# A change to a kernel

A Trainium2 kernel in raw Bass. Each change is traced through the code before it is run; then its result is given, and at the end why.

## The inputs

From the reference program:

~~~python
kernel_name = 'mk_seq_postln_d1_jaxref_r8_b1ae79'
_drawn_inputs = setup_inputs
def setup_inputs(seed: int=0):
    np.random.seed(seed)
    _w = jnp.asarray
    def _L0_attn_setup():
        import jax, jax.numpy as jnp
        import numpy as np
        D_MODEL = 256
        N_HEAD = 16
        HEAD_DIM = D_MODEL // N_HEAD
        SCALE = 1.0 / HEAD_DIM ** 0.5
        key = jax.random.key(seed)
        kx, kq, kk, kv, ko = jax.random.split(key, 5)
        std = 1.0 / np.sqrt(D_MODEL)
        return {'x': jax.random.normal(kx, (2, 256, D_MODEL), dtype=jnp.float32), 'w_q': jax.random.normal(kq, (D_MODEL, D_MODEL), dtype=jnp.float32) * std, 'w_k': jax.random.normal(kk, (D_MODEL, D_MODEL), dtype=jnp.float32) * std, 'w_v': jax.random.normal(kv, (D_MODEL, D_MODEL), dtype=jnp.float32) * std, 'w_o': jax.random.normal(ko, (D_MODEL, D_MODEL), dtype=jnp.float32) * std}
    _L0_attn_in = _L0_attn_setup()
    def _L0_ffn_setup():
        import math
        import jax, jax.numpy as jnp
        import numpy as np
        NUM_EXPERTS = 8
        TOP_K = 2
        CAP_FACTOR = 1.25
        D_MODEL = 256
        D_HIDDEN = 1024
        B, S = (4, 256)
        key = jax.random.key(seed)
        ks = jax.random.split(key, 6)
        x = jax.random.normal(ks[0], (B, S, D_MODEL), dtype=jnp.float32)
        gating_w = jax.random.normal(ks[1], (D_MODEL, NUM_EXPERTS), dtype=jnp.float32) * (1.0 / math.sqrt(D_MODEL))
        w1 = jax.random.normal(ks[2], (NUM_EXPERTS, D_MODEL, D_HIDDEN), dtype=jnp.float32) * (1.0 / math.sqrt(D_MODEL))
        b1 = jnp.zeros((NUM_EXPERTS, D_HIDDEN), dtype=jnp.float32)
        w2 = jax.random.normal(ks[3], (NUM_EXPERTS, D_HIDDEN, D_MODEL), dtype=jnp.float32) * (1.0 / math.sqrt(D_HIDDEN))
        b2 = jnp.zeros((NUM_EXPERTS, D_MODEL), dtype=jnp.float32)
        return {'x': x, 'gating_w': gating_w, 'w1': w1, 'b1': b1, 'w2': w2, 'b2': b2}
    _L0_ffn_in = _L0_ffn_setup()
    _d = {'L0_attn_x': _L0_attn_in['x'], 'L0_attn_w_q': _L0_attn_in['w_q'], 'L0_attn_w_k': _L0_attn_in['w_k'], 'L0_attn_w_v': _L0_attn_in['w_v'], 'L0_attn_w_o': _L0_attn_in['w_o'], 'L0_ffn_gating_w': _L0_ffn_in['gating_w'], 'L0_ffn_w1': _L0_ffn_in['w1'], 'L0_ffn_b1': _L0_ffn_in['b1'], 'L0_ffn_w2': _L0_ffn_in['w2'], 'L0_ffn_b2': _L0_ffn_in['b2']}
    _x0 = _d['L0_attn_x']
    _d['L0_attn_x'] = jax.random.normal(jax.random.fold_in(jax.random.key(seed), 1), (16, 256, 256), dtype=_x0.dtype)
    del _x0
    return _d
def setup_inputs(seed=0):
    import zlib
    import numpy as np
    out = dict(_drawn_inputs(seed))
    spreads = {'L0_ffn_b1': (0.0, 0.1), 'L0_ffn_b2': (0.0, 0.1)}
    factors = {}
    for name, (base, spread) in spreads.items():
        noise = np.random.default_rng([zlib.crc32(name.encode()), seed]).standard_normal(out[name].shape)
        drawn = base * np.exp(spread * noise) if base else spread * noise
        out[name] = jnp.asarray(drawn.astype(out[name].dtype))
    for name, factor in factors.items():
        out[name] = (out[name] * factor).astype(out[name].dtype)
    return out
~~~

## The kernel

This version passes the check below. Parts that the changes do not touch are left out, as marked.

~~~python
from contextlib import ExitStack
import concourse.bass as bass
from concourse import mybir
F32 = mybir.dt.float32
F32R = mybir.dt.float32r
BF16 = mybir.dt.bfloat16
I32 = mybir.dt.int32
U32 = mybir.dt.uint32
ALU = mybir.AluOpType
ACT = mybir.ActivationFunctionType
X = mybir.AxisListType.X
P = 128
EPS = 1e-5
PARTS = 2
GW = 128
HBUF = (0, 1, 0, 1, 2)
def wait_apart(engine, passed, *waits):
    for semaphore, value in waits:
        engine.wait_ge(semaphore, value)
    engine.sem_inc(passed, 1)
def build(nc, x_d, wq_d, wk_d, wv_d, wo_d, gw_d, w1_d, b1_d, w2_d, b2_d, out_d):
    NB, S, D = x_d.shape
    T = NB * S
    R = 16
    H = D // R
    NE, _, FF = w1_d.shape
    TOPK = 2
    CAP = -(-(T * TOPK * 5) // (NE * 4))
    SCALE = R ** -0.5
    QC = S // P
    DK = D // P
    HH = P // R
    FT = FF // P
    BLK = CAP // P
    NC = BLK // QC
    C = QC * P
# ... lines 37 to 45 left out
    def sem(name, ctx=top):
        return ctx.enter_context(nc.semaphore(name))
    def sb(name, shape, dt=F32, ctx=top):
        return ctx.enter_context(nc.sbuf_tensor(name, shape, dt))
    with top:
        wide = [top.enter_context(nc.psum_tensor(f"wide{i}", [P, 2, 512], F32)) for i in range(2)]
        single = [top.enter_context(nc.psum_tensor(f"bank{i}", [P, 512], F32)) for i in range(4)]
        banks = [w[:, i, :] for w in wide for i in range(2)] + [s[:, :] for s in single]
        ident = sb("ident", [P, P])
        b1T = sb("b1T", [P, NE * FT])
        w1_raw = sb("w1_raw", [P, DK, FF])
        w2_raw = sb("w2_raw", [P, FT, D])
        expo = sb("expo", [P, QC])
        w1_loaded, w2_loaded, b2_loaded = sem("w1_loaded"), sem("w2_loaded"), sem("b2_loaded")
        w1_hi_done, w1_lo_done, w2_hi_done, w2_lo_done = sem("w1_hi_done"), sem("w1_lo_done"), sem("w2_hi_done"), sem("w2_lo_done")
        list0_loaded, lists_loaded = sem("list0_loaded"), sem("lists_loaded")
        gathered = [sem(f"gathered{c}") for c in range(NC)]
        stack = [sb(f"stack{i}", [P, H // 2, 2, S], F32R) for i in range(3)]
        space = [t[:, :, :, :].rearrange("p u w t -> p (u w t)") for t in stack]
        w1_hi, w1_lo = (space[1][:, i * DK * FF:(i + 1) * DK * FF].rearrange("p (k f) -> p k f", k=DK) for i in range(2))
        w2_hi, w2_lo = (space[2][:, i * FT * D:(i + 1) * FT * D].rearrange("p (f d) -> p f d", f=FT) for i in range(2))
        rows = [space[0][:, c * QC * D:(c + 1) * QC * D].bitcast(F32).rearrange("p (r d) -> p r d", r=QC) for c in range(NC)]
        lists = space[0][:, NC * QC * D:NC * QC * D + NE * BLK * 2].bitcast(I32).rearrange("p (e j w) -> p e j w", e=NE, w=2)
        attention(nc, locals())
        experts(nc, locals())
def due(turn, offset, count):
    n, rest = divmod(turn - offset, 8)
    return n if rest == 0 and 0 <= n < count else None
# ... lines 74 to 76 left out
def attention(nc, g):
    (x_v, x1_v, acc_v, list_v, x1_d, acc_d, list_d) = (
        g["x_v"], g["x1_v"], g["acc_v"], g["list_v"], g["x1_d"], g["acc_d"], g["list_d"])
    NB, S, D, T, R, H = g["NB"], g["S"], g["D"], g["T"], g["R"], g["H"]
    QC, DK, HH, NE, FT, FF, CAP, BLK = g["QC"], g["DK"], g["HH"], g["NE"], g["FT"], g["FF"], g["CAP"], g["BLK"]
    SCALE, TRASH, TOPK = g["SCALE"], g["TRASH"], g["TOPK"]
    banks, wide, ident, b1T, expo = g["banks"], g["wide"], g["ident"], g["b1T"], g["expo"]
# ... lines 84 to 90 stand in the diff
    with ctx:
        def sem(name):
            return ctx.enter_context(nc.semaphore(name))
        def sb(name, shape, dt=F32):
            return ctx.enter_context(nc.sbuf_tensor(name, shape, dt))
# ... lines 96 to 107 stand in the diff
        ones_f = sb("ones_f", [2, PAIRS, S])
        tok = sb("tok", [P, QC])
        x_sb = [sb(f"x_sb{i}", [P, QC, D]) for i in range(XB)]
        xT_f = sb("xT_f", [P, DK, S])
        xT_hi = [sb(f"xT_hi{i}", [P, DK, S], F32R) for i in range(2)]
        xT_lo = [sb(f"xT_lo{i}", [P, DK, S], F32R) for i in range(2)]
# ... lines 114 to 122 left out
        rec = sb("rec", [P, QC, H])
        attn = sb("attn", [P, QC, D])
        aT_hi = sb("aT_hi", [P, DK, S], F32R)
        aT_lo = sb("aT_lo", [P, DK, S], F32R)
        y = sb("y", [P, QC, D])
        stats = sb("stats", [P, QC, 6])
        mv = sb("mv", [P, QC, 2])
        veps = sb("veps", [P, QC])
        rstd = sb("rstd", [P, QC])
# ... lines 132 to 140 stand in the diff
        hot = [sb(f"hot{i}", [P, QC, TOPK, NE]) for i in range(2)]
# ... lines 142 to 144 left out
        dmx = sb("dmx", [P, QC, NE])
        ex = [sb(f"ex{i}", [P, QC, NE]) for i in range(2)]
# ... lines 147 to 166 left out
        ident0, ident_ready, consts_ready, zeros_ready, filled, tok_done = (
            sem("ident0"), sem("ident_ready"), sem("consts_ready"), sem("zeros_ready"), sem("filled"), sem("tok_done"))
        w_loaded = [sem(f"w_loaded{w}") for w in range(4)]
        wT_ready, wT_hi_done, wT_lo_done = sem("wT_ready"), sem("wT_hi_done"), sem("wT_lo_done")
        b1_loaded, gate_loaded, b1T_ready, b1T_done, gate_done = (
            sem("b1_loaded"), sem("gate_loaded"), sem("b1T_ready"), sem("b1T_done"), sem("gate_done"))
        ones_ready, keys_ready, v_ones = sem("ones_ready"), sem("keys_ready"), sem("v_ones")
        x_loaded = [sem(f"x_loaded{i}") for i in range(XB)]
        xT_ready, xT_copied, xT_hi_done, xT_lo_done = sem("xT_ready"), sem("xT_copied"), sem("xT_hi_done"), sem("xT_lo_done")
        q_ready, q_hi_done, q_lo_done = sem("q_ready"), sem("q_hi_done"), sem("q_lo_done")
        k_ready, k_hi_done, k_lo_done = sem("k_ready"), sem("k_hi_done"), sem("k_lo_done")
        v_ready, v_done = sem("v_ready"), sem("v_done")
        stacked = [sem(f"stacked{i}") for i in range(SB)]
        s_ready, max_done = sem("s_ready"), sem("max_done")
        mT_ready, mT_hi_done, mT_lo_done, shift_in = sem("mT_ready"), sem("mT_hi_done"), sem("mT_lo_done"), sem("shift_in")
        st_ready, exp_done = sem("st_ready"), sem("exp_done")
        pv_ready, u_done = sem("pv_ready"), sem("u_done")
        uT_ready, rec_done, attn_done = sem("uT_ready"), sem("rec_done"), sem("attn_done")
        aT_ready, aT_hi_done, aT_lo_done = sem("aT_ready"), sem("aT_hi_done"), sem("aT_lo_done")
        o_ready, y_done, stats_done, mv_done = sem("o_ready"), sem("y_done"), sem("stats_done"), sem("mv_done")
# ... lines 187 to 194 stand in the diff
        z4_done, z2_done, p4_done, p2_done = sem("z4_done"), sem("z2_done"), sem("p4_done"), sem("p2_done")
# ... lines 196 to 200 left out
        listed = [sem(f"listed{i}") for i in range(4)]
# ... lines 202 to 212 stand in the diff
            return banks[i].rearrange("p (a b) -> p a b", **kw)
# ... lines 214 to 221 stand in the diff
            return SQ if i >= LEFT and i % 2 else SD
        block = ctx.enter_context(nc.Block())
        @block.sync
        def _(sp):
# ... lines 226 to 239 left out
            for turn in range(LAST + 1):
# ... lines 241 to 247 stand in the diff
                    sp.wait_ge(mT_hi_done, n + 1)
                    sp.wait_ge(mT_lo_done, n + 1)
                    for x in range(2):
                        row = HALF * x + KEYS
# ... lines 252 to 258 stand in the diff
                    sp.dma_start(acc_v[n], x1[n % 2][:, :, :]).then_inc(x1_stored[n % 2], 16)
# ... lines 260 to 292 left out
        def _(pool):
# ... lines 294 to 305 left out
            nc.gpsimd.iota(iota_e[:, :], pattern=[[1, NE]], base=0, channel_multiplier=0,
                           allow_small_or_imprecise_dtypes=True).then_inc(consts_ready, 1)
            nc.gpsimd.iota(tok[:, :], pattern=[[P, QC]], base=0, channel_multiplier=1,
                           allow_small_or_imprecise_dtypes=True).then_inc(tok_done, 1)
# ... lines 310 to 319 stand in the diff
                pool.wait_ge(destf_done, m)
                for c in range(QC):
                    ins = nc.gpsimd.tensor_tensor(pick[:, c], hot[m % 2][:, c], s[:, c, :].unsqueeze(1).to_broadcast([P, TOPK, NE]), ALU.mult)
# ... lines 323 to 358 left out
            def into_lists(m, c):
# ... lines 360 to 364 left out
                for k in range(TOPK):
                    nc.gpsimd.indirect_dma_start(
                        out=list_d, out_offset=bass.IndirectOffsetOnAxis(ap=dest[m % 4][:, c, k:k + 1], axis=0),
# ... lines 368 to 377 stand in the diff
                    nc.gpsimd.tensor_tensor(rstd[:, :], veps[:, :], expo[:, :], ALU.pow).then_inc(rstd_done, 1)
# ... lines 379 to 405 stand in the diff
                for c in range(QC):
                    m = due(turn, LIST + 1 + c, NB)
# ... lines 408 to 415 left out
        def _(act):
# ... lines 417 to 420 left out
            for w in range(4):
                act.wait_ge(wT_ready, w + 1)
                for c in range(DK):
                    ins = nc.scalar.activation(by_feature(wT_hi, w, c), from_bank(w, c), ACT.Copy)
# ... lines 425 to 435 stand in the diff
                    act.wait_ge(stacked[(n - 2) % SB], 96 * ((n - 2) // SB + 1))
                nc.scalar.activation(qk[n % 2][:, :, QK_HI[w], :], bank(BC, a=G), ACT.Copy).then_inc(done, 1)
            def u_copy(n, half):
                act.wait_ge(pv_ready, QUADS * n + 2 * half + 2)
# ... lines 440 to 445 stand in the diff
                    act.wait_ge(st_ready, i + 1)
                    if i >= 4:
# ... lines 448 to 469 stand in the diff
                    if n >= 1:
                        act.wait_ge(shift_in, 64 * n)
                    nc.scalar.activation(mT_hi[:, :], banks[BB][0:H, 0:S], ACT.Copy).then_inc(mT_hi_done, 1)
                m = due(turn, X1, NB)
# ... lines 474 to 480 stand in the diff
                                                   scale=rstd[:, c:c + 1])
                    ins.then_inc(x1_done, 1)
# ... lines 483 to 499 stand in the diff
# ... lines 500 to 521 left out
        def _(dve):
            nc.vector.memset(ones_f[:, :, :], 1.0).then_inc(ones_ready, 1)
            for w in range(4):
                dve.wait_ge(wT_hi_done, w + 1)
                for c in range(DK):
                    ins = nc.vector.tensor_tensor(by_feature(wT_lo, w, c), from_bank(w, c),
# ... lines 528 to 571 stand in the diff
                if m >= 2:
                    dve.wait_ge(base_done, min(m - 1, LTAIL))
# ... lines 574 to 591 left out
            def slots(m):
# ... lines 593 to 597 left out
                if m >= 2:
                    dve.wait_ge(pick_done, min(m - 1, LTAIL))
# ... lines 600 to 606 stand in the diff
                    nc.vector.tensor_tensor(pick_t[:, c], hot[m % 2][:, c], slot[m % 2][:, c, :].unsqueeze(1).to_broadcast([P, TOPK, NE]),
                                            ALU.mult).then_inc(last_done, 1)
# ... lines 609 to 624 left out
                nc.vector.tensor_tensor(it[:, :, :, 1].bitcast(F32), e[:, :, 0:TOPK], inv_t[:, :].unsqueeze(2).to_broadcast([P, QC, TOPK]),
                                        ALU.mult).then_inc(weight_done, 1)
# ... lines 627 to 632 stand in the diff
# ... lines 633 to 658 left out
# ... lines 659 to 674 stand in the diff
                    nc.vector.tensor_tensor(aT_lo[:, :, :], bank(BA, a=DK), aT_hi[:, :, :].bitcast(F32),
# ... lines 676 to 691 stand in the diff
# ... lines 692 to 701 left out
        def _(pe):
            pe.wait_ge(ident_ready, 1)
            for w in range(4):
# ... lines 705 to 710 left out
                if w == 0:
                    pe.wait_ge(x_loaded[0], 16)
                    for c in range(DK):
                        for r in range(QC):
# ... lines 715 to 722 stand in the diff
                return ins
            def split_pairs(l_hi, l_lo, r_hi, r_lo):
                return [p for c in range(DK) for p in ((l_hi(c), r_hi(c)), (l_hi(c), r_lo(c)), (l_lo(c), r_hi(c)))]
            def transpose4(bk, src):
                for c in range(DK):
                    for r in range(QC):
                        ins = nc.tensor.transpose(banks[bk][:, c * S + r * P:c * S + r * P + P], src[:, r, c * P:c * P + P], ident[:, :])
                return ins
            def by_feature_tile(w, n):
                hi, lo = xT_hi[n % 2], xT_lo[n % 2]
                for o in range(G):
                    ins = product(banks[BC][:, o * S:o * S + S], split_pairs(
                        lambda i: wT_hi[:, w, i, o * P:o * P + P], lambda i: wT_lo[:, w, i, o * P:o * P + P],
# ... lines 736 to 742 stand in the diff
                st, i = stack[n % SB], PAIRS * n + u
                if i == 0:
                    pe.wait_ge(b1T_done, 1)
                if u == 0:
# ... lines 747 to 752 stand in the diff
# ... lines 753 to 774 left out
# ... lines 775 to 781 stand in the diff
# ... lines 782 to 789 left out
            for turn in range(LAST + 1):
# ... lines 791 to 796 left out
# ... lines 797 to 807 stand in the diff
                    ins.then_inc(mT_ready, 1)
# ... lines 809 to 838 stand in the diff
                        pv(m, t)
# ... lines 840 to 846 stand in the diff
# ... lines 847 to 854 left out
                n = due(turn, K, NB)
                if n is not None:
# ... lines 857 to 902 stand in the diff
    NE, FT, D, DK, FF, C, BLK, NC, QC = g["NE"], g["FT"], g["D"], g["DK"], g["FF"], g["C"], g["BLK"], g["NC"], g["QC"]
    banks, ident, b1T, w1_raw, w2_raw = g["banks"], g["ident"], g["b1T"], g["w1_raw"], g["w2_raw"]
    w1_loaded, w2_loaded = g["w1_loaded"], g["w2_loaded"]
    T, out_d = g["T"], g["out_d"]
    GROUP = 4
    NG = T // P // GROUP
# ... lines 909 to 914 left out
    with ctx:
        def sem(name):
            return ctx.enter_context(nc.semaphore(name))
        def sb(name, shape, dt=F32):
            return ctx.enter_context(nc.sbuf_tensor(name, shape, dt))
# ... lines 920 to 934 left out
        mv = sb("mv2", [P, NG, GROUP, 2])
# ... lines 936 to 938 left out
        rstd = sb("rstd2", [P, NG, GROUP])
        shift = sb("shift2", [P, NG, GROUP])
        acc_loaded = [sem(f"acc_loaded{i}") for i in range(NG)]
        stats_done, mv_done, veps_done, nmean_done, rstd_done, shift_done, out_done, stored = (sem(n) for n in (
            "stats2_done", "mv2_done", "veps2_done", "nmean2_done", "rstd2_done", "shift2_done", "out_done", "out_stored"))
        minus_half_ready = sem("minus_half_ready")
        half_ready, half_biased = sem("half_ready"), sem("half_biased")
        z_ready, h_done, h_hi_done, h_lo_done = sem("z_ready"), sem("h_done"), sem("h_hi_done"), sem("h_lo_done")
        eo_ready, ob_done, ow_done = sem("eo_ready"), sem("ob_done"), sem("ow_done")
        added = [sem(f"added{c}") for c in range(NC)]
        BZ, BO, BT = (0, 1, 2, 3), (4, 5), (6, 7)
        def bank(i, **kw):
            return banks[i].rearrange("p (a b) -> p a b", **kw)
# ... lines 952 to 1204 left out
~~~

## The check

Each version is built for the chip and then run in the instruction-level simulator with its race detector on. The run must end, and the outputs must be finite and agree with the reference within bounds. A version can fail by a data race, a semaphore race, a deadlock, NaN or inf, wrong values, a read of memory that it has not written, or a refusal by the build. The simulator fills memory that was never written with NaN and refuses most reads of bytes that still belong to an earlier tile.

## Change 1, to the kernel above

~~~diff
--- before.py
+++ after.py
@@ -84,7 +84,7 @@
     G = H // HH
     QUADS = H // 4
     PAIRS = H // 2
-    XB, SB, VB = 7, 3, 3
+    XB, SB, VB, ZB = 7, 3, 3, 6
     HALF = P // 2
     KEYS = 3 * R
     ctx = ExitStack()
@@ -96,12 +96,12 @@
         tri = sb("tri", [P, P], BF16)
         ones = sb("ones", [P, P], BF16)
         w_raw = sb("w_raw", [P, 4, DK, D])
-        wT_hi = sb("wT_hi", [P, 4, DK, D], F32R)
-        wT_lo = sb("wT_lo", [P, 4, DK, D], F32R)
+        wT_hi = sb("wT_hi", [P, 4, DK, D + NE], F32R)
+        wT_lo = sb("wT_lo", [P, 4, DK, D + NE], F32R)
         b1_raw = sb("b1_raw", [NE * FT, P])
         gate_raw = sb("gate_raw", [P, DK, NE])
-        gate_hi = sb("gate_hi", [P, DK, GW // NE, NE], F32R)
-        gate_lo = sb("gate_lo", [P, DK, GW // NE, NE], F32R)
+        neg_ones = sb("neg_ones", [P, P])
+        neg_sum = sb("neg_sum", [P, NE])
         iota_e = sb("iota_e", [P, NE])
         fill = sb("fill", [P, NE, BLK, 2], I32)
         zrow = sb("zrow", [P, D])
@@ -132,9 +132,9 @@
         nmean = sb("nmean", [P, QC])
         shift = sb("shift", [P, QC])
         x1 = [sb(f"x1{i}", [P, QC, D]) for i in range(2)]
-        x1T_f = sb("x1T_f", [P, DK, S])
-        x1T_hi = sb("x1T_hi", [P, DK, S], F32R)
-        x1T_lo = sb("x1T_lo", [P, DK, S], F32R)
+        zx = [sb(f"zx{i}", [P, QC, NE]) for i in range(ZB)]
+        zy = sb("zy", [P, QC, NE])
+        lg = sb("lg", [P, QC, NE])
         mx = sb("mx", [P, QC, NE])
         ix = sb("ix", [P, QC, NE], U32)
         ixf = [sb(f"ixf{i}", [P, QC, TOPK]) for i in range(2)]
@@ -187,8 +187,9 @@
         veps_done, rstd_done, nmean_done, shift_done = sem("veps_done"), sem("rstd_done"), sem("nmean_done"), sem("shift_done")
         x1_done = sem("x1_done")
         x1_stored = [sem(f"x1_stored{i}") for i in range(2)]
-        x1T_ready, x1T_copied, x1T_hi_done, x1T_lo_done = sem("x1T_ready"), sem("x1T_copied"), sem("x1T_hi_done"), sem("x1T_lo_done")
-        lg_ready, mx_done, ix_done, ixf_done, hot_done = sem("lg_ready"), sem("mx_done"), sem("ix_done"), sem("ixf_done"), sem("hot_done")
+        zx_done = sem("zx_done")
+        wog_ready, wog_hi_done, wog_lo_done, neg_sum_done = sem("wog_ready"), sem("wog_hi_done"), sem("wog_lo_done"), sem("neg_sum_done")
+        zy_done, lg_done, mx_done, ix_done, ixf_done, hot_done = sem("zy_done"), sem("lg_done"), sem("mx_done"), sem("ix_done"), sem("ixf_done"), sem("hot_done")
         dmx_done, ex_done = sem("dmx_done"), sem("ex_done")
         mask_done, seen_mid, seen_done, pos_ready = sem("mask_done"), sem("seen_mid"), sem("seen_done"), sem("pos_ready")
         over_done, slot_done = sem("over_done"), sem("slot_done")
@@ -202,11 +203,12 @@
         SQ, SD = wide
         BU, BA, BB, BC = 4, 5, 6, 7
         XT, Q, K, V, ST_IN, S0, MT, ST0, PV0 = 0, 2, 4, 8, 7, 12, 20, 23, 25
-        UT, AT, O, LN, X1, X1T, LG, CH, POS, LIST = 35, 37, 38, 41, 45, 46, 49, 52, 54, 58
+        UT, AT, O, LN, LG, CH, EX, X1, POS, LIST = 35, 37, 38, 40, 41, 42, 45, 46, 46, 50
         LAST = 8 * (NB - 1) + LIST + 2
-        TAIL, LTAIL = NB - 2, NB - 4
+        LTAIL = NB - 4
         ALONE, LEFT = ST0 - S0, PAIRS * (NB - 1) + S0 - ST0 + PAIRS + 1
         WB = (4, 5, 6, 2)
+        HALVES = (BA, BB)
         Q_HI, K_LO, Q_LO, K_HI = range(4)
         QK_HI, QK_LO = (Q_HI, K_HI), (Q_LO, K_LO)
         def bank(i, **kw):
@@ -214,8 +216,11 @@
         def from_bank(w, c):
             t = banks[WB[w]][:, c * D:c * D + D]
             return t.rearrange("p (x h r) -> p x h r", h=HH // 2, r=R) if w < 2 else t
+        def gate_columns(t, w):
+            return t[:, w, :, D:D + NE]
         def by_feature(t, w, c):
-            return t[:, w, c].rearrange("p (x r h) -> p x h r", h=HH // 2, r=R) if w < 2 else t[:, w, c]
+            t = t[:, w, c, 0:D]
+            return t.rearrange("p (x r h) -> p x h r", h=HH // 2, r=R) if w < 2 else t
         def score_banks(i):
             return SD if i < ALONE and i % 2 else SQ
         def shifted_banks(i):
@@ -241,7 +246,7 @@
                 n = due(turn, -14, NB)
                 if n is not None:
                     if n >= XB:
-                        sp.wait_ge(y_done, n - XB + 1)
+                        sp.wait_ge(y_done, QC * (n - XB + 1))
                     load_x(n)
                 n = due(turn, MT + 1, NB)
                 if n is not None:
@@ -252,7 +257,7 @@
                         for i, src in enumerate((mT_hi, mT_lo)):
                             sp.dma_start(stack[n % SB][row + i:row + i + 1, :, 0, :].bitcast(F32),
                                          src[PAIRS * x:PAIRS * (x + 1), :].bitcast(F32)).then_inc(shift_in, 16)
-                n = due(turn, X1T, NB)
+                n = due(turn, X1 + 1, NB)
                 if n is not None:
                     sp.wait_ge(x1_done, n + 1)
                     sp.dma_start(x1_v[n], x1[n % 2][:, :, :]).then_inc(x1_stored[n % 2], 16)
@@ -310,10 +315,11 @@
             nc.gpsimd.memset(expo[:, :], -0.5).then_inc(consts_ready, 1)
             nc.gpsimd.memset(minus_one[:, :], -1.0).then_inc(consts_ready, 1)
             nc.gpsimd.memset(seen[0][:, :], 0.0).then_inc(consts_ready, 1)
-            pool.wait_ge(consts_ready, 6)
+            nc.gpsimd.memset(neg_ones[:, :], -1.0).then_inc(consts_ready, 1)
+            pool.wait_ge(consts_ready, 7)
             def entries(m):
                 e, s, it = ex[m % 2], slot[m % 2], item[m % 4]
-                pool.wait_ge(ex_done, m + 1)
+                pool.wait_ge(ex_done, QC * (m + 1))
                 pool.wait_ge(den_done, m)
                 nc.gpsimd.tensor_tensor(z4[:, :, :], e[:, :, 0:4], e[:, :, 4:8], ALU.add).then_inc(z4_done, 1)
                 pool.wait_ge(slot_done, m + 1)
@@ -368,10 +374,22 @@
                         in_=item[m % 4][:, c, k, :], in_offset=None, bounds_check=NE * CAP - 1,
                         oob_is_err=False).then_inc(listed[m % 4], 16)
             for turn in range(LAST + 1):
+                n = due(turn, XT, NB)
+                if n is not None:
+                    pool.wait_ge(xT_copied, n + 1)
+                    if n >= 2:
+                        pool.wait_ge(v_ready, QC * (n - 1))
+                    nc.gpsimd.tensor_copy(xT_hi[n % 2][:, :, :], xT_f[:, :, :]).then_inc(xT_hi_done, 1)
+                n = due(turn, XT + 1, NB)
+                if n is not None:
+                    pool.wait_ge(xT_hi_done, n + 1)
+                    nc.gpsimd.tensor_tensor(xT_lo[n % 2][:, :, :], xT_f[:, :, :], xT_hi[n % 2][:, :, :].bitcast(F32),
+                                            ALU.subtract).then_inc(xT_lo_done, 1)
                 m = due(turn, LN + 1, NB)
                 if m is not None:
                     pool.wait_ge(mv_done, m + 1)
                     pool.wait_ge(x1_done, m)
+                    pool.wait_ge(ex_done, QC * m)
                     nc.gpsimd.tensor_scalar(veps[:, :], mv[:, :, 1], EPS, None, ALU.add).then_inc(veps_done, 1)
                     nc.gpsimd.tensor_scalar(nmean[:, :], mv[:, :, 0], -1.0, None, ALU.mult).then_inc(nmean_done, 1)
                     pool.wait_ge(veps_done, m + 1)
@@ -379,27 +397,6 @@
                     pool.wait_ge(nmean_done, m + 1)
                     pool.wait_ge(rstd_done, m + 1)
                     nc.gpsimd.tensor_tensor(shift[:, :], nmean[:, :], rstd[:, :], ALU.mult).then_inc(shift_done, 1)
-                n = due(turn, XT, NB)
-                if n is not None:
-                    pool.wait_ge(xT_copied, n + 1)
-                    if n >= 2:
-                        pool.wait_ge(v_ready, n - 1)
-                    nc.gpsimd.tensor_copy(xT_hi[n % 2][:, :, :], xT_f[:, :, :]).then_inc(xT_hi_done, 1)
-                n = due(turn, XT + 1, NB)
-                if n is not None:
-                    pool.wait_ge(xT_hi_done, n + 1)
-                    nc.gpsimd.tensor_tensor(xT_lo[n % 2][:, :, :], xT_f[:, :, :], xT_hi[n % 2][:, :, :].bitcast(F32),
-                                            ALU.subtract).then_inc(xT_lo_done, 1)
-                m = due(turn, X1T, TAIL)
-                if m is not None:
-                    pool.wait_ge(x1T_copied, m + 1)
-                    pool.wait_ge(lg_ready, m)
-                    nc.gpsimd.tensor_copy(x1T_hi[:, :, :], x1T_f[:, :, :]).then_inc(x1T_hi_done, 1)
-                m = due(turn, X1T + 1, TAIL)
-                if m is not None:
-                    pool.wait_ge(x1T_hi_done, m + 1)
-                    nc.gpsimd.tensor_tensor(x1T_lo[:, :, :], x1T_f[:, :, :], x1T_hi[:, :, :].bitcast(F32),
-                                            ALU.subtract).then_inc(x1T_lo_done, 1)
                 m = due(turn, LIST, LTAIL)
                 if m is not None:
                     entries(m)
@@ -425,11 +422,8 @@
                 ins.then_inc(wT_hi_done, 1)
                 if w == 0:
                     xT_copy(0)
-            act.wait_ge(b1T_ready, 1)
-            nc.scalar.activation(b1T[:, :], banks[0][:, 0:NE * FT], ACT.Copy).then_inc(b1T_done, 1)
             act.wait_ge(gate_loaded, 16)
-            nc.scalar.activation(gate_hi[:, :, :, :], gate_raw[:, :, :].unsqueeze(2).to_broadcast([P, DK, GW // NE, NE]),
-                                 ACT.Copy).then_inc(gate_done, 1)
+            nc.scalar.activation(gate_columns(wT_hi, 2), gate_raw[:, :, :], ACT.Copy).then_inc(gate_done, 1)
             def qk_hi(n, w, ready, done):
                 act.wait_ge(ready, n + 1)
                 if n >= 2:
@@ -440,6 +434,13 @@
                 act.wait_ge(uT_ready, n)
                 nc.scalar.activation(u_sb[:, 2 * half:2 * half + 2, :], bank(BU, a=2), ACT.Copy).then_inc(u_done, 1)
             for turn in range(LAST + 1):
+                if turn == K + 2:
+                    act.wait_ge(b1T_ready, 1)
+                    nc.scalar.activation(b1T[:, :], banks[0][:, 0:NE * FT], ACT.Copy).then_inc(b1T_done, 1)
+                    act.wait_ge(wog_ready, 1)
+                    nc.scalar.activation(gate_columns(wT_hi, 3), banks[3][:, 0:DK * NE].rearrange("p (c e) -> p c e", e=NE),
+                                         ACT.Copy).then_inc(wog_hi_done, 1)
+                    nc.scalar.activation(neg_sum[:, :], banks[3][:, DK * NE:DK * NE + NE], ACT.Copy).then_inc(neg_sum_done, 1)
                 p = pair_of(turn, ST0, NB)
                 if p is not None:
                     i = PAIRS * p[0] + p[1]
@@ -448,22 +449,26 @@
                         act.wait_ge(pv_ready, (i - 4) // 2 + 1)
                     nc.scalar.activation(probs[:, i % 4].rearrange("p x c t -> p x (c t)"), shifted_banks(i)[:, :, :], ACT.Exp,
                                          scale=SCALE).then_inc(exp_done, 1)
-                m = due(turn, CH + 1, NB)
+                m = due(turn, EX, NB)
                 if m is not None:
                     act.wait_ge(dmx_done, m + 1)
+                    act.wait_ge(rstd_done, m + 1)
                     if m >= 2:
                         act.wait_ge(weight_done, m - 1)
-                    nc.scalar.activation(ex[m % 2][:, :, :], dmx[:, :, :], ACT.Exp).then_inc(ex_done, 1)
-                n = due(turn, V + 1, NB)
-                if n is not None:
-                    act.wait_ge(v_ready, n + 1)
-                    if n >= VB:
-                        act.wait_ge(pv_ready, QUADS * (n - VB + 1))
                     for c in range(QC):
+                        nc.scalar.activation(ex[m % 2][:, c, :], dmx[:, c, :], ACT.Exp, scale=rstd[:, c:c + 1]).then_inc(ex_done, 1)
+                for c in range(QC):
+                    n = due(turn, V + 1 + c, NB)
+                    if n is not None:
+                        act.wait_ge(v_ready, QC * n + c + 1)
+                        if n >= VB:
+                            act.wait_ge(pv_ready, QUADS * (n - VB + 1))
+                        if n >= ZB:
+                            act.wait_ge(zy_done, QC * (n - ZB) + c + 1)
                         dst = v_aug[n % VB][:, c, :, 0:R].rearrange("p (h y) r -> p y h r", y=4)
-                        src = banks[BB][:, c * D:c * D + D].rearrange("p (y h r) -> p y h r", y=4, r=R)
-                        ins = nc.scalar.activation(dst, src, ACT.Copy)
-                    ins.then_inc(v_done, 1)
+                        src = banks[HALVES[c]][:, 0:D].rearrange("p (y h r) -> p y h r", y=4, r=R)
+                        nc.scalar.activation(dst, src, ACT.Copy).then_inc(v_done, 1)
+                        nc.scalar.activation(zx[n % ZB][:, c, :], banks[HALVES[c]][:, D:D + NE], ACT.Copy).then_inc(zx_done, 1)
                 n = due(turn, MT, NB)
                 if n is not None:
                     act.wait_ge(mT_ready, n + 1)
@@ -474,7 +479,6 @@
                 if m is not None:
                     act.wait_ge(shift_done, m + 1)
                     if m >= 2:
-                        act.wait_ge(x1T_ready, m - 1)
                         act.wait_ge(x1_stored[m % 2], 32 * (m // 2))
                     for c in range(QC):
                         ins = nc.scalar.activation(x1[m % 2][:, c, :], y[:, c, :], ACT.Identity, bias=shift[:, c:c + 1],
@@ -483,17 +487,8 @@
                 m = due(turn, AT, NB)
                 if m is not None:
                     act.wait_ge(aT_ready, m + 1)
-                    act.wait_ge(o_ready, m)
+                    act.wait_ge(o_ready, QC * m)
                     nc.scalar.activation(aT_hi[:, :, :], bank(BA, a=DK), ACT.Copy).then_inc(aT_hi_done, 1)
-                m = due(turn, X1T, NB)
-                if m is not None:
-                    act.wait_ge(x1T_ready, m + 1)
-                    act.wait_ge(x1T_lo_done, m)
-                    if m < TAIL:
-                        nc.scalar.activation(x1T_f[:, :, :], bank(BB, a=DK), ACT.Copy).then_inc(x1T_copied, 1)
-                    else:
-                        act.wait_ge(lg_ready, m)
-                        nc.scalar.activation(x1T_hi[:, :, :], bank(BB, a=DK), ACT.Copy).then_inc(x1T_hi_done, 1)
                 m = due(turn, PV0 + 2, NB)
                 if m is not None:
                     u_copy(m, 0)
@@ -528,44 +523,48 @@
                                                   by_feature(wT_hi, w, c).bitcast(F32), ALU.subtract)
                 ins.then_inc(wT_lo_done, 1)
             dve.wait_ge(gate_done, 1)
-            nc.vector.tensor_tensor(gate_lo[:, :, :, :], gate_raw[:, :, :].unsqueeze(2).to_broadcast([P, DK, GW // NE, NE]),
-                                    gate_hi[:, :, :, :].bitcast(F32), ALU.subtract).then_inc(gate_done, 1)
+            nc.vector.tensor_tensor(gate_columns(wT_lo, 2), gate_raw[:, :, :], gate_columns(wT_hi, 2).bitcast(F32),
+                                    ALU.subtract).then_inc(gate_done, 1)
             for i in range(VB):
                 nc.vector.memset(v_aug[i][:, :, :, R:2 * R], 1.0).then_inc(v_ones, 1)
-            dve.wait_ge(consts_ready, 6)
+            dve.wait_ge(consts_ready, 7)
             def qk_lo(n, w, hi_done, lo_done):
                 dve.wait_ge(hi_done, n + 1)
                 nc.vector.tensor_tensor(qk[n % 2][:, :, QK_LO[w], :], bank(BC, a=G),
                                         qk[n % 2][:, :, QK_HI[w], :].bitcast(F32), ALU.subtract).then_inc(lo_done, 1)
-            def heads_out(m):
+            def heads_out(m, c):
+                sums = banks[HALVES[1 - c]].rearrange("p (u r) -> p u r", r=32)[:, :, R]
                 dve.wait_ge(uT_ready, m + 1)
-                dve.wait_ge(attn_done, m)
-                for c in range(QC):
-                    sums = banks[(BA, BB)[c]].rearrange("p (u r) -> p u r", r=32)[:, :, R]
-                    nc.vector.reciprocal(rec[:, c, :], sums).then_inc(rec_done, 1)
+                dve.wait_ge(attn_done, QC * m)
+                nc.vector.reciprocal(rec[:, c, :], sums).then_inc(rec_done, 1)
                 dve.wait_ge(aT_ready, m)
-                for c in range(QC):
-                    dve.wait_ge(rec_done, QC * m + c + 1)
-                    dst = attn[:, c, :].rearrange("p (y h r) -> p h y r", y=4, r=R)
-                    src = banks[(BA, BB)[c]].rearrange("p (h y r) -> p h y r", y=4, r=32)[:, :, :, 0:R]
-                    rc = rec[:, c, :].rearrange("p (h y) -> p h y", y=4).unsqueeze(3).to_broadcast([P, 4, 4, R])
-                    ins = nc.vector.tensor_tensor(dst, src, rc, ALU.mult)
-                ins.then_inc(attn_done, 1)
+                dve.wait_ge(rec_done, QC * m + c + 1)
+                dst = attn[:, c, :].rearrange("p (h y r) -> p h y r", y=4, r=R)
+                src = banks[HALVES[1 - c]].rearrange("p (h y r) -> p h y r", y=4, r=32)[:, :, :, 0:R]
+                rc = rec[:, c, :].rearrange("p (h y) -> p h y", y=4).unsqueeze(3).to_broadcast([P, 4, 4, R])
+                nc.vector.tensor_tensor(dst, src, rc, ALU.mult).then_inc(attn_done, 1)
             def largest(m):
-                lg = banks[BA].rearrange("p (c e) -> p c e", e=GW)
-                dve.wait_ge(lg_ready, m + 1)
+                dve.wait_ge(mv_done, m + 1)
+                dve.wait_ge(zy_done, QC * (m + 1))
+                dve.wait_ge(ix_done, m)
+                if m == 0:
+                    dve.wait_ge(neg_sum_done, 1)
+                for c in range(QC):
+                    nc.vector.scalar_tensor_tensor(lg[:, c, :], neg_sum[:, :], mv[:, c, 0:1], zy[:, c, :],
+                                                   ALU.mult, ALU.add).then_inc(lg_done, 1)
                 dve.wait_ge(dmx_done, m)
                 for c in range(QC):
-                    ins = nc.vector.max(mx[:, c, :], lg[:, c, 0:NE])
+                    dve.wait_ge(lg_done, QC * m + c + 1)
+                    ins = nc.vector.max(mx[:, c, :], lg[:, c, :])
                 ins.then_inc(mx_done, 1)
                 dve.wait_ge(mx_done, m + 1)
                 dve.wait_ge(ixf_done, m)
                 for c in range(QC):
-                    ins = nc.vector.max_index(ix[:, c, :], mx[:, c, :], lg[:, c, 0:NE])
+                    ins = nc.vector.max_index(ix[:, c, :], mx[:, c, :], lg[:, c, :])
                 ins.then_inc(ix_done, 1)
             def chosen(m):
                 dve.wait_ge(mx_done, m + 1)
-                dve.wait_ge(ex_done, m)
+                dve.wait_ge(ex_done, QC * m)
                 nc.vector.tensor_tensor(dmx[:, :, :], mx[:, :, :], mx[:, :, 0:1].to_broadcast([P, QC, NE]),
                                         ALU.subtract).then_inc(dmx_done, 1)
                 dve.wait_ge(ix_done, m + 1)
@@ -600,7 +599,7 @@
                 nc.vector.tensor_tensor(slot[m % 2][:, :, :], pos, over[:, :, :], ALU.add).then_inc(slot_done, 1)
             def last_entries(m):
                 e, it = ex[m % 2], item[m % 4]
-                dve.wait_ge(ex_done, m + 1)
+                dve.wait_ge(ex_done, QC * (m + 1))
                 nc.vector.tensor_reduce(zsum_t[:, :], e[:, :, :], X, ALU.add).then_inc(last_done, 1)
                 dve.wait_ge(slot_done, m + 1)
                 for c in range(QC):
@@ -627,6 +626,10 @@
                 dve.wait_ge(token_done, m + 1)
                 nc.vector.tensor_scalar(tok[:, :], tok[:, :], float(S), None, ALU.add).then_inc(tok_done, 1)
             for turn in range(LAST + 1):
+                if turn == K + 2:
+                    dve.wait_ge(wog_hi_done, 1)
+                    nc.vector.tensor_tensor(gate_columns(wT_lo, 3), banks[3][:, 0:DK * NE].rearrange("p (c e) -> p c e", e=NE),
+                                            gate_columns(wT_hi, 3).bitcast(F32), ALU.subtract).then_inc(wog_lo_done, 1)
                 p = pair_of(turn, S0, NB)
                 if p is not None:
                     n, u = p
@@ -659,16 +662,18 @@
                 m = due(turn, LN, NB)
                 if m is not None:
                     for c in range(QC):
-                        dve.wait_ge(y_done, m + 1)
+                        dve.wait_ge(y_done, QC * m + c + 1)
                         nc.vector.bn_stats(stats[:, c, :], y[:, c, :]).then_inc(stats_done, 1)
                     dve.wait_ge(shift_done, m)
+                    dve.wait_ge(lg_done, QC * m)
                     for c in range(QC):
                         dve.wait_ge(stats_done, QC * m + c + 1)
                         ins = nc.vector.bn_aggr(mv[:, c, :], stats[:, c, :])
                     ins.then_inc(mv_done, 1)
-                m = due(turn, UT, NB)
-                if m is not None:
-                    heads_out(m)
+                for c in range(QC):
+                    m = due(turn, UT + c, NB)
+                    if m is not None:
+                        heads_out(m, c)
                 m = due(turn, AT, NB)
                 if m is not None:
                     dve.wait_ge(aT_hi_done, m + 1)
@@ -676,16 +681,15 @@
                                             ALU.subtract).then_inc(aT_lo_done, 1)
                 m = due(turn, O + 1, NB)
                 if m is not None:
-                    dve.wait_ge(o_ready, m + 1)
                     dve.wait_ge(x_loaded[m % XB], 16 * (m // XB + 1))
                     dve.wait_ge(x1_done, m)
-                    nc.vector.tensor_tensor(y[:, :, :], bank(BA, a=QC), x_sb[m % XB][:, :, :], ALU.add).then_inc(y_done, 1)
-                m = due(turn, X1T, NB)
-                if m is not None and m >= TAIL:
-                    dve.wait_ge(x1T_hi_done, m + 1)
-                    nc.vector.tensor_tensor(x1T_lo[:, :, :], bank(BB, a=DK), x1T_hi[:, :, :].bitcast(F32),
-                                            ALU.subtract).then_inc(x1T_lo_done, 1)
-                m = due(turn, LG + 1, NB)
+                    dve.wait_ge(zx_done, QC * (m + 1))
+                    dve.wait_ge(lg_done, QC * m)
+                    for c in range(QC):
+                        dve.wait_ge(o_ready, QC * m + c + 1)
+                        nc.vector.tensor_tensor(y[:, c, :], banks[HALVES[c]][:, 0:D], x_sb[m % XB][:, c, :], ALU.add).then_inc(y_done, 1)
+                        nc.vector.tensor_tensor(zy[:, c, :], banks[HALVES[c]][:, D:D + NE], zx[m % ZB][:, c, :], ALU.add).then_inc(zy_done, 1)
+                m = due(turn, LG, NB)
                 if m is not None:
                     largest(m)
             for i in range(PARTS):
@@ -715,8 +719,6 @@
                             ins = nc.tensor.transpose(banks[BC][:, c * S + r * P:c * S + r * P + P],
                                                       x_sb[0][:, r, c * P:c * P + P], ident[:, :])
                     ins.then_inc(xT_ready, 1)
-            pe.wait_ge(b1_loaded, 16)
-            nc.tensor.transpose(banks[0][:, 0:NE * FT], b1_raw[:, :], ident[0:NE * FT, 0:NE * FT]).then_inc(b1T_ready, 1)
             def product(out, pairs):
                 for i, (l, r) in enumerate(pairs):
                     ins = nc.tensor.matmul(out, l, r, start=(i == 0), stop=(i == len(pairs) - 1))
@@ -736,7 +738,7 @@
                         lambda i: hi[:, i, :], lambda i: lo[:, i, :]))
                 return ins
             def by_row_tile(bk, src_hi, src_lo, w, c):
-                return product(banks[bk][:, c * D:c * D + D], split_pairs(
+                return product(banks[bk][:, 0:D + NE], split_pairs(
                     lambda i: src_hi[:, i, c * P:c * P + P], lambda i: src_lo[:, i, c * P:c * P + P],
                     lambda i: wT_hi[:, w, i, :], lambda i: wT_lo[:, w, i, :]))
             def scores(n, u):
@@ -747,6 +749,8 @@
                     pe.wait_ge(stacked[n % SB], 96 * (n // SB + 1))
                 if i == 1:
                     pe.wait_ge(wT_lo_done, 4)
+                    pe.wait_ge(wog_lo_done, 1)
+                    pe.wait_ge(neg_sum_done, 1)
                 pe.wait_ge(max_done, max(i - 1, 0) if i < ALONE else i)
                 out = score_banks(i)
                 for c in range(QC):
@@ -775,7 +779,7 @@
             def pv(n, t):
                 pe.wait_ge(exp_done, PAIRS * n + 2 * t + 2)
                 if t == 0:
-                    pe.wait_ge(v_done, n + 1)
+                    pe.wait_ge(v_done, QC * (n + 1))
                     if n < VB:
                         pe.wait_ge(v_ones, n + 1)
                 if t % 2 == 0:
@@ -797,11 +801,13 @@
                 n = due(turn, MT, NB)
                 if n is not None:
                     pe.wait_ge(max_done, PAIRS * (n + 1))
-                    pe.wait_ge(v_done, min(n + 2, NB))
+                    pe.wait_ge(v_done, QC * min(n + 2, NB))
+                    pe.wait_ge(zx_done, QC * min(n + 2, NB))
                     if n >= 2:
-                        pe.wait_ge(attn_done, n - 1)
-                    if n >= 4:
-                        pe.wait_ge(x1T_copied, n - 3)
+                        pe.wait_ge(attn_done, QC * (n - 2) + 1)
+                    if n >= 3:
+                        pe.wait_ge(y_done, QC * (n - 2))
+                        pe.wait_ge(zy_done, QC * (n - 2))
                     for c in range(QC):
                         ins = nc.tensor.transpose(banks[BB][0:H, c * P:c * P + P],
                                                   negm[n % 2][:, c].rearrange("p x u -> p (x u)"), ident[:, :])
@@ -809,30 +815,20 @@
                 m = due(turn, UT, NB)
                 if m is not None:
                     pe.wait_ge(u_done, 2 * m + 2)
-                    pe.wait_ge(y_done, m)
-                    pe.wait_ge(v_done, min(m + 4, NB))
+                    pe.wait_ge(y_done, QC * m)
+                    pe.wait_ge(zy_done, QC * m)
+                    pe.wait_ge(v_done, QC * min(m + 4, NB))
+                    pe.wait_ge(zx_done, QC * min(m + 4, NB))
                     pe.wait_ge(mT_lo_done, min(m + 2, NB))
-                    if m >= 2:
-                        pe.wait_ge(x1T_copied, m - 1)
-                    if m >= 2:
-                        pe.wait_ge(ix_done, m - 1)
                     for c in range(QC):
                         for t in range(QUADS):
-                            ins = nc.tensor.transpose(banks[(BA, BB)[c]][:, t * P:t * P + P],
+                            ins = nc.tensor.transpose(banks[HALVES[1 - c]][:, t * P:t * P + P],
                                                       u_sb[:, t, c * P:c * P + P], ident[:, :])
                     ins.then_inc(uT_ready, 1)
                 m = due(turn, AT, NB)
                 if m is not None:
-                    pe.wait_ge(attn_done, m + 1)
+                    pe.wait_ge(attn_done, QC * (m + 1))
                     transpose4(BA, attn).then_inc(aT_ready, 1)
-                m = due(turn, X1T, NB)
-                if m is not None:
-                    pe.wait_ge(x1_done, m + 1)
-                    pe.wait_ge(mT_lo_done, min(m + 4, NB))
-                    pe.wait_ge(v_done, min(m + 5, NB))
-                    pe.wait_ge(attn_done, min(m + 2, NB))
-                    pe.wait_ge(x1T_lo_done, m)
-                    transpose4(BB, x1[m % 2]).then_inc(x1T_ready, 1)
                 for t in range(QUADS):
                     m = due(turn, PV0 + 2 * t, NB)
                     if m is not None:
@@ -840,7 +836,7 @@
                 m = due(turn, POS, NB)
                 if m is not None:
                     pe.wait_ge(seen_done, m + 1)
-                    pe.wait_ge(k_lo_done, min(m + 7, NB))
+                    pe.wait_ge(k_lo_done, min(m + 6, NB))
                     pe.wait_ge(slot_done, m)
                     for c in range(QC):
                         out = banks[BC][:, c * NE:c * NE + NE]
@@ -857,46 +853,49 @@
                     pe.wait_ge(q_lo_done, n + 1)
                     pe.wait_ge(wT_lo_done, 2)
                     by_feature_tile(1, n).then_inc(k_ready, 1)
-                n = due(turn, V, NB)
-                if n is not None:
-                    if n >= 2:
-                        pe.wait_ge(mT_lo_done, n - 1)
-                    if n >= 4:
-                        pe.wait_ge(attn_done, n - 3)
-                    if n >= 5:
-                        pe.wait_ge(x1T_copied, n - 4)
-                    pe.wait_ge(wT_lo_done, 3)
-                    by_row_tile(BB, xT_hi[n % 2], xT_lo[n % 2], 2, 0)
-                    by_row_tile(BB, xT_hi[n % 2], xT_lo[n % 2], 2, 1).then_inc(v_ready, 1)
-                m = due(turn, O, NB)
-                if m is not None:
-                    pe.wait_ge(aT_lo_done, m + 1)
-                    by_row_tile(BA, aT_hi, aT_lo, 3, 0)
-                m = due(turn, O + 1, NB)
-                if m is not None:
-                    by_row_tile(BA, aT_hi, aT_lo, 3, 1).then_inc(o_ready, 1)
-                for c in range(QC):
-                    m = due(turn, LG + c, NB)
+                if turn == K + 1:
+                    pe.wait_ge(b1_loaded, 16)
+                    nc.tensor.transpose(banks[0][:, 0:NE * FT], b1_raw[:, :], ident[0:NE * FT, 0:NE * FT]).then_inc(b1T_ready, 1)
+                    pe.wait_ge(gate_loaded, 16)
+                    pe.wait_ge(consts_ready, 7)
+                    for c in range(DK):
+                        for r in range(QC):
+                            nc.tensor.matmul(banks[3][:, c * NE:c * NE + NE], w_raw[:, 3, r, c * P:c * P + P], gate_raw[:, r, :],
+                                             start=(r == 0), stop=(r == QC - 1))
+                    for r in range(DK):
+                        ins = nc.tensor.matmul(banks[3][:, DK * NE:DK * NE + NE], neg_ones[:, :], gate_raw[:, r, :],
+                                               start=(r == 0), stop=(r == DK - 1))
+                    ins.then_inc(wog_ready, 1)
+                for c in range(QC):
+                    n = due(turn, V + c, NB)
+                    if n is not None:
+                        pe.wait_ge(v_done, QC * (n - 1) + c + 1 if n else 0)
+                        pe.wait_ge(zx_done, QC * (n - 1) + c + 1 if n else 0)
+                        if c == 1 and n >= 2:
+                            pe.wait_ge(mT_lo_done, n - 1)
+                        if n >= 4:
+                            pe.wait_ge(y_done, QC * (n - 4) + c + 1)
+                            pe.wait_ge(zy_done, QC * (n - 4) + c + 1)
+                        if c == 0:
+                            pe.wait_ge(wT_lo_done, 3)
+                            pe.wait_ge(gate_done, 2)
+                        by_row_tile(HALVES[c], xT_hi[n % 2], xT_lo[n % 2], 2, c).then_inc(v_ready, 1)
+                for c in range(QC):
+                    m = due(turn, O + c, NB)
                     if m is not None:
                         if c == 0:
-                            pe.wait_ge(x1T_lo_done, m + 1)
-                            pe.wait_ge(y_done, min(m + 2, NB))
-                            pe.wait_ge(ix_done, m)
-                            if m == 0:
-                                pe.wait_ge(gate_done, 2)
-                        ins = product(banks[BA][:, c * GW:c * GW + GW], split_pairs(
-                            lambda i: x1T_hi[:, i, c * P:c * P + P], lambda i: x1T_lo[:, i, c * P:c * P + P],
-                            lambda i: gate_hi[:, i, :, :].rearrange("p t e -> p (t e)"),
-                            lambda i: gate_lo[:, i, :, :].rearrange("p t e -> p (t e)")))
-                        if c == QC - 1:
-                            ins.then_inc(lg_ready, 1)
+                            pe.wait_ge(aT_lo_done, m + 1)
+                            pe.wait_ge(wog_lo_done, 1)
+                        else:
+                            pe.wait_ge(mT_lo_done, min(m + 3, NB))
+                        by_row_tile(HALVES[c], aT_hi, aT_lo, 3, c).then_inc(o_ready, 1)
                 n = due(turn, XT, NB)
                 if n is not None and n > 0:
                     pe.wait_ge(x_loaded[n % XB], 16 * (n // XB + 1))
                     if n >= 1:
                         pe.wait_ge(k_lo_done, n)
-                    if n >= 7:
-                        pe.wait_ge(slot_done, n - 6)
+                    if n >= 6:
+                        pe.wait_ge(slot_done, n - 5)
                     transpose4(BC, x_sb[n % XB]).then_inc(xT_ready, 1)
 def experts(nc, g):
     x1_d, acc_d, list_v, w1_d, w2_d, b2_d = g["x1_d"], g["acc_d"], g["list_v"], g["w1_d"], g["w2_d"], g["b2_d"]
~~~

### Trace

1. The diff, hunk by hunk.
 - `ZB = 6` is added. `wT_hi/lo` widen to `D + NE` = 264 columns. `gate_hi/lo` go, `neg_ones` and `neg_sum` come.
 - `x1T_*` go; `zx[6]`, `zy`, `lg` and their semaphores come.
 - Offsets: LN 40, LG 41, CH 42, EX 45, X1 46, POS 46, LIST 50. `HALVES = (BA, BB)` = banks 5 and 6.
 - SP: the `y_done` wait is scaled by QC, and the x1 store moves to X1 + 1.
 - Pool: a seventh `consts_ready` increment, xT work moved ahead of LN, an `ex_done` wait added.
 - ACT: b1T, wog and neg_sum copies at turn 6; exp scaled by `rstd`; V copies per half plus `zx`.
 - DVE: `heads_out` per half with a new `dst` pattern, new `largest`, y and zy per half.
 - PE: wog and neg_sum products into bank 3, V and O split per half over banks 5 and 6, UT halves swapped, X1T and LG products removed.

2. Gate algebra. `w_raw[:, 3, r, c*P:...]` as stationary with `gate_raw[:, r, :]` gives, for input feature i, the sum over o of Wo[o,i]·g[o,e], which is what columns 256..263 of `wT_*[:, 3]` need. Columns 256..263 of weight 2 hold the gate itself, so `zx` = x·g and `zy` = y·g. `neg_ones` gives −sum(g) on every partition, and `lg` = zy − mean·sum(g). The exp takes `scale=rstd`, which is positive, so top-2 order survives. Output width is 264 fp32 = 1056 bytes, inside one 2 KiB bank. The algebra holds.

3. Who writes the new bytes before a read? Weight 2's gate columns: ACT hi, DVE lo, `gate_done` 2 waited on by PE at V, c = 0. Weight 3's: `wog_lo_done` waited on by PE at O. `neg_sum`: `neg_sum_done` waited on at m = 0. `neg_ones`: `consts_ready` 7. Columns 256..263 of weights 0 and 1 stay unwritten, but `by_feature_tile` reads only `o*P:o*P+P`. No read precedes its write.

4. Banks 0 and 3 at turn 5. `scores` i = 0 waits for `b1T_done`; i = 1 adds `wog_lo_done` and `neg_sum_done` before bank 3 is reused. One detail: ACT increments `wog_hi_done`, then reads bank 3 again for `neg_sum`, while DVE needs only `wog_hi_done` to read bank 3. The Trainium skill's PSUM page says ACT and DVE reads of one bank and quadrant collide on silicon. Both accesses are reads, so no byte is contested; whether the detector counts this pair is not shown. It stays a possible conflict.

5. Banks 5 and 6 over a middle trip, m = 4. V(7) c=0 is at turn 64 in bank 5, c=1 at 65 in bank 6, with ACT reads at 65 and 66. UT(4) at 67 waits for `v_done` and `zx_done` 16, `y_done` and `zy_done` 8, and `mT_lo_done` 6. It writes c=0 into bank 6 and c=1 into bank 5. `heads_out(4,0)` at 67 reads bank 6, giving `attn_done` 9; MT(6) at 68 waits for 2·4+1 = 9. `heads_out(4,1)` reads bank 5; AT(4) at 69 waits for 10. O(4) c=0 at 70 waits for `aT_lo_done` 5; c=1 at 71 in bank 6 waits for `mT_lo_done` 7, which is MT(6). V(8) c=0 at 72 waits for `y_done` 9 and c=1 for 10. Each reuse is closed.

6. First and last trips. V(0): waits with value 0 pass, and `wT_lo_done` 3 frees banks 5 and 6. V(2) c=1 at turn 25 waits for `mT_lo_done` 1 from MT(0) at 20. At m = 15, `min(m + 4, 16)` and `min(m + 3, 16)` cap at values that are reached. No turn waits on a later turn of the other engine in these pairs, so no cycle appears here.

7. Statistic buffers. `mv` is rewritten after `shift_done` m and `lg_done` 2m. `rstd` is rewritten after `x1_done` m and `ex_done` 2m; for m = 4 that exp was at turn 69 and Pool's step is at 73. `lg` is rewritten after `ix_done` m, `zy` after `lg_done` 2m. `zx[n % 6]` is rewritten after `zy_done` 2(n−6)+c+1. `y` is rewritten after `x1_done` m. The x1 buffers need only `x1_stored` 32·(m // 2), since X1T no longer reads them. xT slots wait for `v_ready` 2(n−1), which covers both halves of V(n−2). These close.

8. Bank 7. POS(m) at 8m+46 waits for `k_lo_done` m+6, covering K(m+5) at 8m+44; XT(n) waits for `slot_done` n−5, so XT(6) at 48 follows POS(0) at 46. Hidden `consts_ready` waiters, if any, cannot be judged.

9. Head order in `heads_out`: does the new `dst` put each head where Wo expects it? V's copy is `dst = v_aug[...].rearrange("p (h y) r -> p y h r", y=4)` from `src ... "p (y h r) -> p y h r"`. So natural head 4y+h sits in slot 4h+y. A quad t holds slots 4t..4t+3, hence heads t, 4+t, 8+t, 12+t. After the UT transpose, the bank's columns split as `"p (h y r) -> p h y r", y=4, r=32`: h is the quad, y the place in it, and the value is head 4y+h.

10. The earlier `dst` was `attn[:, c, :].rearrange("p (y h r) -> p h y r", y=4, r=R)`: column 64y+16h, natural head 4y+h. The new one is `"p (h y r) -> p h y r"`: column 64h+16y. With h = 1, y = 0, natural head 1 formerly went to columns 16..31 and now goes to 64..79, head 4's place. With h = 0, y = 1, head 4 now goes to 16..31. Only heads with h = y (0, 5, 10, 15) stay put; 12 of 16 move.

11. Is there a compensation elsewhere? The V copy keeps both patterns, changing only the bank slice. `by_feature` for w = 2 and w = 3 returns `t[:, w, c, 0:D]` unpermuted, so the rows of `wT_*[:, 3]` remain natural input features. `transpose4(BA, attn)` keeps column order. The wog product uses `w_raw[:, 3]` in natural order as well. `rec`'s `(h y)` pattern matches the source and is unaffected. Nothing undoes the permutation, so attention times Wo uses the wrong weight rows for 12 heads.

12. Effect. All indices stay in range and every byte of `attn` is written, so nothing is NaN. The Wo product is a different finite vector for every token; `y`, LN, routing and expert outputs all follow it. Random weights make the error of the order of the attention term itself.

13. Weighing: the permuted heads are certain on every schedule and give finite wrong outputs. The shared read of bank 3 is a possible conflict with no contested byte, ranked second. The forecast is wrong values.

Verdict before the run: it gives wrong values (chance of passing: 3 in 100).

### Result

The version failed with a data race.

~~~text
PsumBankConflict: PSUM bank conflict (core 0): DVE READ(wide1) and the earlier Activation READ(wide1) both use PSUM bank 3, partitions 0-31, and nothing orders them: the earlier instruction is Activation instruction #15 and engine DVE is only synchronized with Activation instructions through #14.
Prior Instruction I-1448 : ACT Activation out=[dt.float32@neg_sum_set:[[8, 128], [1, 8]]] in=[dt.float32@wide1_set+528:[[1024, 128], [1, 8]], 0, 1, 0] func=ActivationFunctionType.Copy  update:S[neg_sum_done]++1
Current Instruction I-2468 : DVE TensorTensor wait:S[wog_hi_done]>=1 out=[dt.float32r@wT_lo_set+1840:[[2112, 128], [264, 2], [1, 8]]] in=[dt.float32@wide1_set+512:[[1024, 128], [1, 16]], dt.float32@wT_hi_set+1840:[[2112, 128], [264, 2], [1, 8]]] op=AluOpType.subtract  update:S[wog_lo_done]++1
~~~

## Trying a fix

Step 4 found it: I-1448, ACT's `neg_sum` copy, and I-2468, DVE's `wog_lo_done` subtract, both read bank 3, and `wog_hi_done` stops at ACT #14. DVE must also await `neg_sum_done`. Steps 9 to 11's permuted `dst` is a separate fault; its old pattern returns.

~~~diff
--- before.py
+++ after.py
@@ -540,5 +540,5 @@
                 dve.wait_ge(aT_ready, m)
                 dve.wait_ge(rec_done, QC * m + c + 1)
-                dst = attn[:, c, :].rearrange("p (h y r) -> p h y r", y=4, r=R)
+                dst = attn[:, c, :].rearrange("p (y h r) -> p h y r", y=4, r=R)
                 src = banks[HALVES[1 - c]].rearrange("p (h y r) -> p h y r", y=4, r=32)[:, :, :, 0:R]
                 rc = rec[:, c, :].rearrange("p (h y) -> p h y", y=4).unsqueeze(3).to_broadcast([P, 4, 4, R])
@@ -629,4 +629,5 @@
                 if turn == K + 2:
                     dve.wait_ge(wog_hi_done, 1)
+                    dve.wait_ge(neg_sum_done, 1)
                     nc.vector.tensor_tensor(gate_columns(wT_lo, 3), banks[3][:, 0:DK * NE].rearrange("p (c e) -> p c e", e=NE),
                                             gate_columns(wT_hi, 3).bitcast(F32), ALU.subtract).then_inc(wog_lo_done, 1)
~~~

The new wait puts both ACT reads of bank 3 before the DVE read. It adds no cycle: ACT's `neg_sum` copy needs only `wog_ready`, which PE raises at turn 5. Restoring `dst` returns head 4y+h to columns 64y+16h, matching the natural rows of Wo. The race stopped the run early, so another conflict over banks 5 and 6 or a hidden count may still show; the printed waits make that the smaller risk. Chance of passing: 82 in 100.

The patched version stopped with an error in the simulator.

~~~text
RuntimeError: Attempt to update semaphore #222 added3 but uncleared and last updated by listed3
~~~

### A second try, on top of the first

The first fault is gone; its patch allocated no semaphore, so the message shows a fault of change 1 that the race hid. `added3`, in `experts`, received number 222, last updated by `listed3`, in `attention`, and not cleared. Change 1 drops four `x1T_*` semaphores and `lg_ready`, but adds `zx_done`, three `wog_*`, `neg_sum_done`, `zy_done` and `lg_done`: net plus two. In `experts`' printed order `added3` is number 30 of 31, so exactly two, `added3` and `added4`, would spill. That fits an allocator which hands out fresh numbers first and then the freed ones, `listed3` first; this order is likely, as it is not printed. The repair tried here saves two. `wog_ready` can be count 2 of PE's `b1T_ready`, and `neg_sum_done` count 2 of ACT's `wog_hi_done`; each keeps one incrementing engine.

~~~diff
--- before.py
+++ after.py
@@ -189,5 +189,5 @@
         x1_stored = [sem(f"x1_stored{i}") for i in range(2)]
         zx_done = sem("zx_done")
-        wog_ready, wog_hi_done, wog_lo_done, neg_sum_done = sem("wog_ready"), sem("wog_hi_done"), sem("wog_lo_done"), sem("neg_sum_done")
+        wog_hi_done, wog_lo_done = sem("wog_hi_done"), sem("wog_lo_done")
         zy_done, lg_done, mx_done, ix_done, ixf_done, hot_done = sem("zy_done"), sem("lg_done"), sem("mx_done"), sem("ix_done"), sem("ixf_done"), sem("hot_done")
         dmx_done, ex_done = sem("dmx_done"), sem("ex_done")
@@ -438,8 +438,8 @@
                     act.wait_ge(b1T_ready, 1)
                     nc.scalar.activation(b1T[:, :], banks[0][:, 0:NE * FT], ACT.Copy).then_inc(b1T_done, 1)
-                    act.wait_ge(wog_ready, 1)
+                    act.wait_ge(b1T_ready, 2)
                     nc.scalar.activation(gate_columns(wT_hi, 3), banks[3][:, 0:DK * NE].rearrange("p (c e) -> p c e", e=NE),
                                          ACT.Copy).then_inc(wog_hi_done, 1)
-                    nc.scalar.activation(neg_sum[:, :], banks[3][:, DK * NE:DK * NE + NE], ACT.Copy).then_inc(neg_sum_done, 1)
+                    nc.scalar.activation(neg_sum[:, :], banks[3][:, DK * NE:DK * NE + NE], ACT.Copy).then_inc(wog_hi_done, 1)
                 p = pair_of(turn, ST0, NB)
                 if p is not None:
@@ -549,5 +549,5 @@
                 dve.wait_ge(ix_done, m)
                 if m == 0:
-                    dve.wait_ge(neg_sum_done, 1)
+                    dve.wait_ge(wog_hi_done, 2)
                 for c in range(QC):
                     nc.vector.scalar_tensor_tensor(lg[:, c, :], neg_sum[:, :], mv[:, c, 0:1], zy[:, c, :],
@@ -628,6 +628,5 @@
             for turn in range(LAST + 1):
                 if turn == K + 2:
-                    dve.wait_ge(wog_hi_done, 1)
-                    dve.wait_ge(neg_sum_done, 1)
+                    dve.wait_ge(wog_hi_done, 2)
                     nc.vector.tensor_tensor(gate_columns(wT_lo, 3), banks[3][:, 0:DK * NE].rearrange("p (c e) -> p c e", e=NE),
                                             gate_columns(wT_hi, 3).bitcast(F32), ALU.subtract).then_inc(wog_lo_done, 1)
@@ -752,5 +751,5 @@
                     pe.wait_ge(wT_lo_done, 4)
                     pe.wait_ge(wog_lo_done, 1)
-                    pe.wait_ge(neg_sum_done, 1)
+                    pe.wait_ge(wog_hi_done, 2)
                 pe.wait_ge(max_done, max(i - 1, 0) if i < ALONE else i)
                 out = score_banks(i)
@@ -867,5 +866,5 @@
                         ins = nc.tensor.matmul(banks[3][:, DK * NE:DK * NE + NE], neg_ones[:, :], gate_raw[:, r, :],
                                                start=(r == 0), stop=(r == DK - 1))
-                    ins.then_inc(wog_ready, 1)
+                    ins.then_inc(b1T_ready, 1)
                 for c in range(QC):
                     n = due(turn, V + c, NB)
~~~

The attention count returns to that of the passing kernel, so `added3` and `added4` should get fresh numbers again. ACT's wait for `b1T_ready` 1 tolerates PE's second increment, which follows the counted one on PE. Every `wog_hi_done` wait asks for its final count, 2, and ACT reaches it without DVE, so no cycle arises. The remaining risk is wrong values or a fault in the experts' part, small since the run already got beyond the attention phase. Chance of passing: 89 in 100.

The patched version passed the check.

The run confirms the ordering patch and the return to the earlier semaphore count. The restored `dst` was never run alone, and the patched version was not run on a chip. It cures the faults and gives up separate semaphores. The allocator's order is not printed, and `added3` as "number 30 of 31" counts the printed lines only. "ACT reaches it without DVE" is false: PE's turn 4 waits for `q_lo_done`. Likewise, "needs only `wog_ready`" omits ACT's preceding wait for `b1T_ready`.

## Why change 1 failed

The Trainium skill's PSUM page decides the first case: two engines may not access one bank and quadrant at once, reads against reads and disjoint columns included. Before the change no printed setup line used bank 3. `WB` is `(4, 5, 6, 2)`, and the b1 transpose went to bank 0, read by ACT alone.

A chip could be harmed too. By that page overlapping reads raise `PSUM_COLLISION` and mostly return wrong data, and ACT's second copy follows its first directly. No chip run shows this pair.

The second fault is what the simulator's second message reports: a semaphore whose number is handed out again while it still holds an earlier owner's count must be cleared before a new owner updates it. The Trainium skill's overview gives 256 semaphores per NeuronCore. The kernel's earlier, smaller count kept `experts` clear of this refusal. The two merges are sound because PE alone increments `b1T_ready` and ACT alone increments `wog_hi_done`, each in its own order.

The trace in hindsight. Step 4 found the exact pair and then set it aside: "Both accesses are reads, so no byte is contested; whether the detector counts this pair is not shown." It had just cited the PSUM page's rule that such reads collide, yet it weighed the pair by contested bytes, which that rule does not require.

Step 13 then ranked this as "a possible conflict" below the wrong values. The missing order holds on every schedule, and a race stops the run before outputs are compared.

Steps 9 to 12 read the changed `dst` correctly. The patched version has `"p (y h r) -> p h y r"` again. No message reaches that fault; wrong values from it alone are likely, not run.

Step 1 named only some of the semaphores that come and go and did not count them. Five go and seven come, a sum that the diff alone allows. No step asked whether two more still fit beside those of `experts`, so the second fault was missed.

To carry over. When one engine accesses a PSUM bank several times and another engine accesses the same bank and quadrant after waiting on the increment of an earlier access, check that each of the first engine's accesses is ordered before or after the other's, by that wait or another, even where both sides only read and their columns are disjoint. When a change adds semaphores, also count them against those that it drops.
